# Adaptively normalised multi-head attention with rotary positions and gated residual output

A Trainium2 kernel in raw Bass, and a series of changes to it. Each change is traced through the code, then its result is given.

The kernel normalises and modulates x tiles of 128 rows, projects them to q, k and v as split high and low F32R products, and writes the attention output through a gate onto the residual. A loop over steps `s`, one per group of four heads, overlaps the scores of group `s` with the projection of tile `s + 6` and the output projection of an older tile. The tensor engine writes eight PSUM banks named `SA`, `SM`, `MB`, `O` and `Y`, the scalar engine takes exponentials and makes copies, the vector engine makes maxima, low parts and gated rows, and the Pool engine rotates, scales and issues accumulating DMAs over the keys. Each engine has its own instruction stream, and the streams are ordered only by counted semaphores that are incremented on completion and waited for with `wait_ge`.

## The inputs

The reference program's inputs, by name, type and shape:

~~~text
x: float32 [16, 512, 512]
cond_1024: float32 [16, 512]
L0_cond_position: float32 [512, 8, 2]
L0_cond_mod_w: float32 [512, 1536]
L0_cond_mod_b: float32 [1536]
L0_cond_w_qkv: float32 [512, 1536]
L0_cond_w_out: float32 [512, 512]
L0_cond_q_norm_w: float32 [32]
L0_cond_k_norm_w: float32 [32]
~~~

## The kernel

This version passes the check below. Parts that the changes do not touch are left out, as marked.

~~~python
from contextlib import ExitStack
import concourse.bass as bass
from concourse import mybir
ALU = mybir.AluOpType
ACT = mybir.ActivationFunctionType
AX = mybir.AxisListType
F32 = mybir.dt.float32
F32R = mybir.dt.float32r
P = 128
NEWTON = 4
FIRST_TILES = ((0, 1), (1, 4), (4, 6))
FT = 6
def cond_attention_kernel(nc, x, cond, position, mod_w, mod_b, w_qkv, w_out, q_norm_w, k_norm_w, out):
    NB, T, D = x.shape
    E = q_norm_w.shape[0]
    H = D // E
    TT = T // P
    DT = D // P
    HG = P // E
    NG = H // HG
    R = E // 2
    PAIRS = R // 2
    EPS = 1e-6
    SCALE = float(E) ** -0.5
    NT = NB * TT
    NS = NB * NG
    assert TT == 4 and DT == 4 and HG == 4 and NG == 4 and NT == NS
    LAST = NS - 1
    mod_rows = nc.dram_tensor("mod_rows", (NB, 3 * D), F32, kind="Internal").ap()
    x_t = x.rearrange("b (t p) d -> b t p d", p=P)
    out_t = out.rearrange("b (t p) d -> b t p d", p=P)
    def tile(n):
        return 0 <= n < NT
    def group(g):
        return 0 <= g < NS
    def late(g):
        return group(g) and g > NT - 6
    homes, spare = [(0, 1, 2, 3)], TT
    for g in range(1, NS):
        b = homes[-1]
        if g < NS - NG:
            homes.append((b[1], b[3], b[0], b[2]))
        else:
            homes.append((spare, b[1], b[3], b[0]))
            spare = b[2]
    def raw_count(n, j):
        return 1 + n + 2 * j if n < 2 else 2 * n + j + 1
    with ExitStack() as ctx:
        def sb(name, shape, dt=F32):
            return ctx.enter_context(nc.sbuf_tensor(name, shape, dt))
        def sem(name):
            return ctx.enter_context(nc.semaphore(name))
        wqkv_hi = sb("wqkv_hi", [P, DT, 3 * D], F32R)
        wqkv_lo = sb("wqkv_lo", [P, DT, 3 * D], F32R)
# ... lines 55 to 91 left out
        SA = ctx.enter_context(nc.psum_tensor("SA", [P, 2, 512], F32))
        SM = ctx.enter_context(nc.psum_tensor("SM", [P, 2, 512], F32))
        MB = ctx.enter_context(nc.psum_tensor("MB", [P, 2, 512], F32))
        O = ctx.enter_context(nc.psum_tensor("O", [P, 512], F32))
        Y = ctx.enter_context(nc.psum_tensor("Y", [P, 512], F32))
# ... lines 97 to 150 left out
        mod_sb = oT_rows[0:NB, 1:4, :]
        sel_first = gated[:, P:2 * P]
        sel = gated[:, 2 * P:2 * P + NB]
        wout_raw = probs[:, 3]
        w_mean = gated[:, 0:DT * 2 * H].rearrange("p (j c h) -> p j c h", j=2, c=DT)
        pos_sb = xres[:, 0:TT * R].rearrange("p (t c) -> p t c", t=TT)
        norm_w = xres[:, TT * R:TT * R + 2 * E].rearrange("p (j e) -> p j e", j=2)
        first_x = [xin[:, 0, :], xin[:, 1, :], vals[:, 0, 2, :], vals[:, 0, 3, :]]
        last_gated = [rows[:, 0, t, 0, :] for t in range(TT)]
        last_res = [shift_scale[:, 0, :], shift_scale[:, 1, :], rows[:, 0, 2, 1, :], rows[:, 0, 3, 1, :]]
        last_hi = [hT_hi[:, i].rearrange("p c t -> p (c t)") for i in range(2)] + [qk_hi[:, 0, j, :] for j in range(2)]
        last_lo = [hT_lo[:, i].rearrange("p c t -> p (c t)") for i in range(2)] + [qk_lo[:, 0, j, :] for j in range(2)]
        last_banks = [MB[:, 1, :], Y[:], SM[:, 1, :], SA[:, 0, :]]
        def x_rows(n):
            return first_x[n] if n < TT else xin[:, n % 2, :]
        def x_bank(n):
            return Y[:] if FT <= n < FT + 5 else SA[:, 1, :]
        def x_buffers(n):
            if n < 2:
                return tuple(a[:, 1, n, :].rearrange("p (c t) -> p c t", c=DT) for a in (qk_hi, qk_lo))
            return hT_hi[:, n % 2], hT_lo[:, n % 2]
        def group_out(g):
            return oT[:, :, g % NG, :] if (g // NG) % 2 else oT[:, g % NG, :, :]
        def tile_out(n):
            return oT[:, n % TT, :, :] if (n // TT) % 2 else oT[:, :, n % TT, :]
        def key_probs(g, t):
            if homes[g][t] == TT:
                return rows[:, 0, 0:2].rearrange("p t j n -> p (t j) n")
            return probs[:, homes[g][t]]
        def head_rows(i):
            return slice(E * i, E * (i + 1))
        def qm_bank(i):
            return SM[:, i, :] if i < 2 else MB[:, i - 2, :]
        def s_bank(i):
            return SA[:, i, :] if i < 2 else SM[:, i - 2, :]
        block = ctx.enter_context(nc.Block())
        @block.sync
        def _(sp):
# ... lines 189 to 193 left out
            def load_weight(j):
                sp.dma_start(w_raw[j], w_qkv[:, j * D:(j + 1) * D].rearrange("(c p) n -> p c n", p=P)
                             ).then_inc(ld_w[j], 16)
            def load_modulation(j):
                sp.dma_start(modw_raw[j], mod_w[:, j * D:(j + 1) * D].rearrange("(c p) n -> p c n", p=P)
                             ).then_inc(ld_mod[j], 16)
            def load_bias(j):
                sp.dma_start(bias_rows[j][0:E, :], mod_b[j * D:(j + 1) * D].rearrange("(a n) -> a n", a=1)
                             .to_broadcast([E, D])).then_inc(ld_modb[j], 16)
            def load_first(n):
                sp.dma_start(x_rows(n), x_t[0, n]).then_inc(ld_first[n], 16)
            load_modulation(1)
            load_modulation(0)
# ... lines 207 to 221 left out
            def load_x(n):
                sp.wait_ge(xT_done, n - 3 if n < TT + 2 else n - 1)
                sp.dma_start(xin[:, n % 2, :], x_t[n // TT, n % TT]).then_inc(ld_x[n % 2], 16)
            def load_gate(b):
                if b > 0:
                    sp.wait_ge(y_gated, TT * b)
                sp.dma_start(gate[:], mod_rows[b:b + 1, 2 * D:3 * D].to_broadcast([P, D])).then_inc(ld_gate, 16)
            def load_shift_scale(b):
                sp.wait_ge(x_norm, TT * b)
                sp.dma_start(shift_scale[:].rearrange("p j n -> p (j n)"),
                             mod_rows[b:b + 1, 0:2 * D].to_broadcast([P, 2 * D])).then_inc(ld_ss, 16)
            def load_residual(n):
                if n == 0:
                    sp.wait_ge(tables_ready, 1)
                else:
                    sp.wait_ge(st_y, 16 * n)
                sp.dma_start(xres[:], x_t[n // TT, n % TT]).then_inc(ld_res, 16)
            def store(n):
                sp.wait_ge(res_added, n + 1)
                sp.dma_start(out_t[n // TT, n % TT], xres[:]).then_inc(st_y, 16)
# ... lines 242 to 253 left out
            for s in range(LAST + 1):
# ... lines 255 to 258 left out
                if s == LAST:
                    sp.wait_ge(qkT_done, 2 * (NS - NG))
                    for t in range(TT):
                        sp.dma_start(last_res[t], x_t[NB - 1, t]).then_inc(ld_last[t], 16)
                if s - 5 >= 0:
                    store(s - 5)
# ... lines 265 to 270 left out
            for t in range(TT):
                sp.wait_ge(last_added[t], 1)
                sp.dma_start(out_t[NB - 1, t], last_res[t]).then_inc(st_y, 16)
            sp.wait_ge(st_y, 16 * NT)
        @block.tensor
        def _(pe):
            def transpose_x(n):
                pe.wait_ge(x_norm, n + 1)
                if n > 0:
                    pe.wait_ge(h_hi, n)
                    pe.wait_ge(h_lo, n)
                if FT <= n < FT + 5:
                    pe.wait_ge(v_out, n - 1)
                elif n >= FT:
                    pe.wait_ge(s_exp, 2 * (TT * (n - FT) + 1) + 2)
                for k in range(DT):
                    mm = pe.transpose(x_bank(n)[:, k * P:(k + 1) * P], x_rows(n)[:, k * P:(k + 1) * P], ident[:])
                mm.then_inc(xT_done, 1)
            def begin_projection(n, j, bank, count):
                x_hi, _ = x_buffers(n)
                cols = slice(j * D, (j + 1) * D)
                pe.wait_ge(h_hi, n + 1)
                for k in range(count):
                    pe.matmul(bank, x_hi[:, k, :], wqkv_hi[:, k, cols], start=(k == 0), stop=False)
            def project(n, j, bank, begun=0):
                x_hi, x_lo = x_buffers(n)
                cols = slice(j * D, (j + 1) * D)
                pe.wait_ge(h_hi, n + 1)
                if n < 2:
                    pe.wait_ge(w_high[j], 1)
                for k in range(begun, DT):
                    pe.matmul(bank, x_hi[:, k, :], wqkv_hi[:, k, cols], start=(k == 0), stop=False)
                pe.wait_ge(h_lo, n + 1)
                for k in range(DT):
                    pe.matmul(bank, x_lo[:, k, :], wqkv_hi[:, k, cols], start=False, stop=False)
                if n < 2:
                    pe.wait_ge(w_low[j], 1)
                for k in range(DT):
                    mm = pe.matmul(bank, x_hi[:, k, :], wqkv_lo[:, k, cols], start=False, stop=(k == DT - 1))
                mm.then_inc((q_done, k_done, v_done)[j], 1)
            def project_out(n, bank, first, last):
                for m in range(first, last):
                    g, (o, w) = m // 3, ((o_hi, wout_hi), (o_hi, wout_lo), (o_lo, wout_hi))[m % 3]
                    mm = pe.matmul(bank, o[:, g, :], w[:, g, :], start=(m == 0), stop=(m == 11))
                if last == 12:
                    mm.then_inc(y_done, 1)
            def project_last(t, first, last):
                bank = last_banks[t]
                for g in range(first, last):
                    for i, (o, w) in enumerate(((last_hi, wout_hi), (last_hi, wout_lo), (last_lo, wout_hi))):
                        mm = pe.matmul(bank, o[g][:, t * P:(t + 1) * P], w[:, g, :],
                                       start=(g == 0 and i == 0), stop=(g == NG - 1 and i == 2))
                if last == NG:
                    mm.then_inc(y_done, 1)
            def transpose_qk(g, j):
                b, i = g // NG, g % NG
                if i == 0:
                    pe.wait_ge(rope_step, 6 * (TT * b + 3) + 3 * (j + 1))
                if g == 0:
                    pe.wait_ge(v_out, TT)
                elif j == 0:
                    pe.wait_ge(max_out, 2 * TT * g)
                for t in range(TT):
                    mm = pe.transpose(MB[:, j, t * P:(t + 1) * P], rows[:, b % 2, t, j, i * P:(i + 1) * P], ident[:])
                mm.then_inc(qkT_done, 1)
            def scores_by_query(g, t):
# ... lines 337 to 343 left out
                if g > 0:
                    pe.wait_ge(s_exp, 2 * (n - TT) + 1)
                cols = slice(t * P, (t + 1) * P)
                for i in range(HG):
                    r = head_rows(i)
                    mm = pe.matmul(qm_bank(i), qk_hi[r, g % 2, 0, cols], qk_hi[r, g % 2, 1, :], start=True, stop=True)
                mm.then_inc(qm_done, 1)
            def scores_by_query_half(g, t, half):
                n = TT * g + t
                if t == 0 and half == 0:
                    pe.wait_ge(qk_low, 2 * g + 2)
                pe.wait_ge(max_out, 2 * n + half)
                cols = slice(t * P, (t + 1) * P)
                for i in range(2):
                    r = head_rows(2 * half + i)
                    mm = pe.matmul(MB[:, i, :], qk_hi[r, g % 2, 0, cols], qk_hi[r, g % 2, 1, :], start=True, stop=True)
                mm.then_inc(qm_half, 1)
            def transpose_c(g):
                pe.wait_ge(max_out, 2 * TT * (g + 1))
                if g > 0:
                    pe.wait_ge(s_exp, 2 * TT * g)
                else:
                    pe.wait_ge(raw_out, raw_count(5, 1))
                for t in range(TT):
                    mm = pe.transpose(SA[:, 0, t * P:(t + 1) * P].bitcast(F32R), cst[:, t, :], ident_r[:])
                mm.then_inc(cT_done, 1)
            def scores_by_key(g, t):
                n = TT * g + t
                if t == 0:
                    pe.wait_ge(cT_out, g + 1)
                    if g == 0:
                        pe.wait_ge(h_hi, 6)
                        pe.wait_ge(h_lo, 6)
                if n > 0:
                    pe.wait_ge(s_exp, 2 * n)
                if t == 0 or (group(g + 1) and not late(g + 1)):
                    pe.wait_ge(max_out, 2 * (n + TT - 1) + 1)
                if t == 2 and g >= 5 and tile(g + 6):
                    pe.wait_ge(h_hi, g + 7)
                    pe.wait_ge(h_lo, g + 7)
                cols = slice(t * P, (t + 1) * P)
                ring = g % 2
                for a, c in ((qk_hi, qk_hi), (qk_hi, qk_lo), (qk_lo, qk_hi)):
                    for i in range(HG):
                        r = head_rows(i)
                        pe.matmul(s_bank(i), a[r, ring, 1, cols], c[r, ring, 0, :],
                                  start=(a is qk_hi and c is qk_hi), stop=False)
                for i in range(HG):
                    r = head_rows(i)
                    mm = pe.matmul(s_bank(i), ones_r[r, :], cT[r, :], start=False, stop=True)
                mm.then_inc(s_done, 1)
            def weigh_values(g, t):
                n = TT * g + t
                b = g // NG
                pe.wait_ge(s_exp, 2 * n + 2)
                pe.wait_ge(v_out, TT * b + t + 1)
                if t == 0:
                    if g > 0:
                        pe.wait_ge(o_out, g)
                    else:
                        pe.wait_ge(gate_out, 1)
                for i in range(HG):
                    h = HG * (g % NG) + i
                    mm = pe.matmul(O[head_rows(i), :], vals[:, b % 2, t, E * h:E * (h + 1)],
                                   key_probs(g, t)[:, i, :],
                                   start=(t == 0), stop=(t == TT - 1), skip_group_check=True)
                mm.then_inc(pv_step, 1)
            def add_over_keys(g):
                if late(g):
                    pe.wait_ge(first_added, 16 * (g + 1))
                    pe.wait_ge(second_added, 16 * (g + 1))
                else:
                    pe.wait_ge(keys_summed, g + 1)
                parts = (0, 2) if late(g) else (2,)
                for t in parts:
                    for i in range(HG):
                        mm = pe.matmul(Y[head_rows(i), :], ones_r[:, 0:E].bitcast(F32),
                                       key_probs(g, t)[:, i, :],
                                       start=(t == parts[0]), stop=(t == 2), skip_group_check=True)
                mm.then_inc(ones_done, 1)
            def add_last_sums(t):
                for i in range(HG):
                    mm = pe.matmul(MB[head_rows(i), 0, :], ones_r[:, 0:E].bitcast(F32),
                                   key_probs(LAST, t)[:, i, :],
                                   start=(t == 0), stop=(t == 3), skip_group_check=True)
                if t == 3:
                    mm.then_inc(ones_done, 1)
            pe.wait_ge(consts, 5)
            pe.wait_ge(silu_ready, 1)
            for c in range(DT):
                mm = pe.transpose(SA[:, 0, c * NB:(c + 1) * NB], silu_sb[:, c * P:(c + 1) * P], ident[0:NB, 0:NB])
            mm.then_inc(siluT_done, 1)
            def modulation_parts(j, bank):
                pe.wait_ge(ld_mod[j], 16)
                for c in range(DT):
                    mm = pe.matmul(bank[head_rows(c), :], siluT[:, c, :], modw_raw[j][:, c, :],
                                   start=True, stop=True, skip_group_check=True)
                mm.then_inc(mod_partial, 1)
            pe.wait_ge(siluT_ready, 1)
            modulation_parts(1, SM[:, 1, :])
# ... lines 444 to 448 left out
            for j in (1, 0):
                pe.matmul(SM[0:NB, j, :], sel, parts_sb[:, j, :], start=True, stop=True).then_inc(mod_product, 1)
            transpose_x(0)
            project(0, 0, Y[:])
# ... lines 453 to 459 left out
            project(1, 1, MB[:, 0, :])
            pe.wait_ge(v_out, 1)
            project(2, 0, MB[:, 1, :])
            transpose_x(3)
# ... lines 464 to 496 left out
            for s in range(LAST + 1):
# ... lines 498 to 525 left out
                if n >= 0:
                    pe.wait_ge(o_high, n + 1)
                    pe.wait_ge(sum_ln, s - 1)
                    if tile(s + 4):
                        pe.wait_ge(v_out, s + 5)
                    if n == 0:
                        pe.wait_ge(wout_low, 1)
                    if s == LAST:
                        pe.wait_ge(y_gated, NT - TT - 1)
                    project_out(n, Y[:], 0, 2)
                if late(s + 1):
# ... lines 537 to 544 left out
                if n >= 0:
                    project_out(n, Y[:], 4, 12)
                scores_by_key(s, 2)
                if late(s + 1):
                    scores_by_query_half(s + 1, 2, 0)
                if s > 0:
                    if n >= 0:
                        pe.wait_ge(y_gated, n + 1)
                    else:
                        pe.wait_ge(h_hi, s + 7)
                        pe.wait_ge(h_lo, s + 7)
                    add_over_keys(s - 1)
                weigh_values(s, 1)
                if s == LAST:
                    add_last_sums(1)
                    pe.wait_ge(last_low, 2)
                    project_last(0, 0, 2)
                if late(s + 1):
                    scores_by_query_half(s + 1, 2, 1)
                elif group(s + 1):
                    scores_by_query(s + 1, 2)
                if tile(s + 6):
                    if s > 0:
                        pe.wait_ge(sum_ln, s)
                    else:
                        pe.wait_ge(h_lo, s + 7)
                    project(s + 6, 0, Y[:])
                scores_by_key(s, 3)
                if late(s + 1):
                    scores_by_query_half(s + 1, 3, 0)
                weigh_values(s, 2)
                if s == LAST:
                    add_last_sums(2)
                    pe.wait_ge(sum_ln, LAST)
                    project_last(1, 0, 2)
                if tile(s + 6):
# ... lines 581 to 586 left out
                if s == LAST - 1:
                    pe.wait_ge(o_low, NT - TT - 1)
                    pe.wait_ge(sum_ln, s)
                    project_out(NT - TT - 2, Y[:], 0, 12)
# ... lines 591 to 598 left out
            project_last(3, 0, 3)
            pe.wait_ge(last_low, NG)
            for t in range(TT):
                project_last(t, 3, 4)
        @block.scalar
        def _(act):
            act.preload_act_table_set("natural_log_exp_and_others")
            act.wait_ge(ld_cond, 16)
            act.activation(silu_sb, cond_sb, ACT.Exp, scale=-1.0).then_inc(cond_exp, 1)
            def weight_high(j):
                act.activation(wqkv_hi[:, :, j * D:(j + 1) * D], w_raw[j], ACT.Copy).then_inc(w_high[j], 1)
            def x_high(n):
                act.wait_ge(xT_done, n + 1)
                if n > 3:
                    act.wait_ge(v_done, n - 1)
                act.activation(x_buffers(n)[0].rearrange("p c t -> p (c t)"), x_bank(n), ACT.Copy
                               ).then_inc(h_hi, 1)
            def guess_first_roots(m):
                a, b = FIRST_TILES[m]
                if m == 0:
                    act.wait_ge(stats_set, 2)
                act.wait_ge(first_stat[m], 2 * (b - a))
                act.activation(first_rstd[:, a:b], first_stats[:, a:b, 1], ACT.Ln, bias=eps[:]
                               ).then_inc(first_ln[m], 1)
                act.wait_ge(first_ln[m], 1)
                act.activation(first_rstd[:, a:b], first_rstd[:, a:b], ACT.Exp, scale=-0.5
                               ).then_inc(first_guess[m], 1)
            def guess_roots(n):
                if n >= FT and tile(n):
                    act.wait_ge(x_stats, 2 * (n - FT) + 2)
                act.wait_ge(ss_done, 2 * (n - 1))
                if n > FT:
                    act.wait_ge(x_norm, min(n, NT))
                if n > 2:
                    act.wait_ge(qk_norm, n - 2)
                act.activation(ln_var[:], stats[:, 1:], ACT.Ln, bias=eps[:]).then_inc(root_ln, 1)
                act.wait_ge(root_ln, n - 1)
                act.activation(rstd[:], ln_var[:], ACT.Exp, scale=-0.5).then_inc(root_guess, 1)
            def move_qk(n, j, bank):
                b, t = n // TT, n % TT
                act.wait_ge((q_done, k_done)[j], n + 1)
                if t == 0 and j == 0:
                    if b > 1:
                        act.wait_ge(qkT_done, 2 * NG * (b - 1))
                    elif b == 1:
                        act.wait_ge(mod_partial, 2)
                act.activation(rows[:, b % 2, t, j, :], bank, ACT.Copy).then_inc(raw_out, 1)
            def square(n, j):
                act.wait_ge(raw_out, raw_count(n, j))
                if n > 0 or j > 0:
                    act.wait_ge(ss_done, 2 * n + j)
                act.activation(squares[:], rows[:, (n // TT) % 2, n % TT, j, :], ACT.Square, scale=SCALE
                               ).then_inc(squared, 1)
            def move_v(n, bank):
                b, t = n // TT, n % TT
                act.wait_ge(v_done, n + 1)
                if n == 0:
                    act.wait_ge(parts_out, 2)
                elif n < TT:
                    act.wait_ge(xT_done, 4)
                elif n == TT:
                    act.wait_ge(w_low[2], 1)
                if b > 1:
                    act.wait_ge(pv_step, TT * (NG * (b - 2) + 3) + t + 1)
                act.activation(vals[:, b % 2, t, :], bank, ACT.Copy).then_inc(v_out, 1)
            def move_c(g):
                act.wait_ge(cT_done, g + 1)
                if g > 0:
                    act.wait_ge(s_done, TT * g)
                act.activation(cT[:], SA[:, 0, :], ACT.Copy).then_inc(cT_out, 1)
            def high_qk(g, j):
                act.wait_ge(qkT_done, 2 * g + j + 1)
                if g == 1:
                    act.wait_ge(v_done, 2)
                elif g > 1:
                    act.wait_ge(s_done, TT * (g - 1))
                if g == 0 and j == 0:
                    act.wait_ge(pass_set, 1 + HG)
                act.activation(qk_hi[:, g % 2, j, :], MB[:, j, :], ACT.Copy, scale=pass_w[:, j:j + 1]
                               ).then_inc(qk_high, 1)
            def move_o(g):
                b = g // NG
                act.wait_ge(pv_step, TT * (g + 1))
                if g == 0:
                    act.wait_ge(st_gate, 16)
                if b > 0:
                    act.wait_ge(o_low, g - NG + 1)
                act.activation(group_out(g), O[:].rearrange("p (t n) -> p t n", t=TT), ACT.Copy).then_inc(o_out, 1)
            def output_high(n):
                act.wait_ge(o_scaled, NG * (n // TT + 1))
                if n > 0:
                    act.wait_ge(y_done, n)
                act.activation(o_hi[:], tile_out(n), ACT.Copy).then_inc(o_high, 1)
            def log_sums(g, sums):
                act.wait_ge(ones_done, g + 1)
                if g > 0:
                    act.wait_ge(o_scaled, g)
                else:
                    act.wait_ge(parts_out, 3)
                act.activation(sum_inv[:], sums, ACT.Ln).then_inc(sum_ln, 1)
            def inverse_sums(g):
                act.wait_ge(sum_ln, g + 1)
                act.activation(sum_inv[:], sum_inv[:], ACT.Exp, scale=-1.0).then_inc(sum_ready, 1)
            def key_exponentials(g, t, half):
                n = TT * g + t
                if half == 0:
                    act.wait_ge(s_done, n + 1)
                    if g >= NS - NG and t == 0:
                        act.wait_ge(qkT_done, 2 * (NS - NG))
                        act.wait_ge(ones_done, g - 1)
                    elif g >= NS - NG and t == 1:
                        act.wait_ge(pv_step, TT * (g - 1) + 2)
                        act.wait_ge(first_added, 16 * g)
                    elif g >= NS - NG and t == 2:
                        act.wait_ge(pv_step, TT * g)
                        act.wait_ge(second_added, 16 * g)
                    elif g >= NS - NG:
                        act.wait_ge(ones_done, g)
                    elif g > 0 and t == 0:
                        act.wait_ge(pv_step, TT * (g - 1) + 2)
                        act.wait_ge(first_added, 16 * g)
                    elif g > 0 and t == 1:
                        act.wait_ge(pv_step, TT * g)
                        act.wait_ge(second_added, 16 * g)
                    elif g > 0 and t == 2:
                        act.wait_ge(keys_summed, g)
                    elif g > 0:
                        act.wait_ge(ones_done, g)
                    elif t == 0:
                        act.wait_ge(w_low[0], 1)
                    elif t == 1:
                        act.wait_ge(w_low[1], 1)
                    elif t == 2:
                        act.wait_ge(mod_partial, 3)
                    else:
                        act.wait_ge(wout_low, 1)
                a = key_probs(g, t)
                if half == 0:
                    act.activation(a[:, 2:4, :], SM[:], ACT.Exp).then_inc(s_exp, 1)
                else:
                    act.activation(a[:, 0:2, :], SA[:], ACT.Exp).then_inc(s_exp, 1)
            guess_first_roots(0)
            for j in (1, 0):
                act.wait_ge(mod_first, 2 - j)
                act.activation(shift_scale[:, j, :], MB[:, j, :], ACT.Copy, bias=float(j)).then_inc(mod_out, 1)
            act.wait_ge(w_centred[0], 1)
            weight_high(0)
            x_high(0)
            for j in (1, 0):
                act.wait_ge(mod_product, 2 - j)
                act.activation(mod_sb[:, j, :], SM[0:NB, j, :], ACT.Copy, bias=float(j)).then_inc(mod_out, 1)
            guess_first_roots(1)
            act.wait_ge(ld_w[2], 16)
# ... lines 752 to 756 left out
            act.wait_ge(ld_wout, 16)
            act.activation(wout_hi[:], wout_raw, ACT.Copy).then_inc(wout_high, 1)
            square(0, 0)
            move_qk(1, 0, MB[:, 0, :])
# ... lines 761 to 841 left out
        def _(dve):
# ... lines 843 to 863 left out
            def modulation_sum(m, j, bank):
                dve.wait_ge(ld_modb[j], 16)
                dve.wait_ge(mod_partial, m + 1)
                dve.tensor_tensor(parts_sb[:, j, :], bank, bias_rows[j], ALU.add).then_inc(parts_out, 1)
            def first_statistics(m):
                a, b = FIRST_TILES[m]
                for n in range(a, b):
                    dve.wait_ge(*((ld_first[n], 16) if n < TT else (ld_x[n % 2], 16)))
                    dve.bn_stats(bn[:, n % TT, :], x_rows(n)).then_inc(first_stat[m], 1)
                dve.wait_ge(first_stat[m], b - a)
                for n in range(a, b):
                    dve.bn_aggr(first_stats[:, n, :], bn[:, n % TT, :]).then_inc(first_stat[m], 1)
            def first_inverse_roots(m):
                a, b = FIRST_TILES[m]
                half, work, root = half_var[:, a:b], newton[:, a:b], first_rstd[:, a:b]
                dve.wait_ge(first_stat[m], 2 * (b - a))
                dve.tensor_scalar(half, first_stats[:, a:b, 1], EPS, -0.5, ALU.add, ALU.mult
                                  ).then_inc(first_step[m], 1)
                dve.wait_ge(first_guess[m], 1)
                dve.tensor_tensor(work, root, root, ALU.mult).then_inc(first_step[m], 1)
                dve.wait_ge(first_step[m], 2)
                dve.tensor_tensor(work, work, half, ALU.mult).then_inc(first_step[m], 1)
                dve.wait_ge(first_step[m], 3)
                dve.scalar_tensor_tensor(root, work, 1.5, root, ALU.add, ALU.mult).then_inc(first_step[m], 1)
            def x_statistics(n):
                dve.wait_ge(ld_x[n % 2], 16 * ((n - TT) // 2 + 1))
                if n > FT:
                    dve.wait_ge(x_stats, 2 * (n - FT))
                dve.bn_stats(bn[:, 0, :], x_rows(n)).then_inc(x_stats, 1)
            def aggregate_x(n):
                dve.wait_ge(x_stats, 2 * (n - FT) + 1)
                if n > FT:
                    dve.wait_ge(x_norm, n)
                dve.bn_aggr(stats[:, 0:2], bn[:, 0, :]).then_inc(x_stats, 1)
            def square_sums(n, j):
                dve.wait_ge(squared, 2 * n + j + 1)
                if n > 0:
                    dve.wait_ge(newton_step, NEWTON * n)
                dve.tensor_reduce(stats[:, 2 + j * H:2 + (j + 1) * H],
                                  squares[:].rearrange("p (h e) -> p h e", e=E), AX.X, ALU.add
                                  ).then_inc(ss_done, 1)
            def inverse_roots(n):
                done = NEWTON * (n - 2)
                if n >= FT and tile(n):
                    dve.wait_ge(x_stats, 2 * (n - FT) + 2)
                dve.wait_ge(ss_done, 2 * (n - 1))
                if n > 2:
                    dve.wait_ge(newton_step, done)
                dve.tensor_scalar(half_var[:], stats[:, 1:], EPS, -0.5, ALU.add, ALU.mult).then_inc(newton_step, 1)
                dve.wait_ge(root_guess, n - 1)
                dve.tensor_tensor(newton[:], rstd[:], rstd[:], ALU.mult).then_inc(newton_step, 1)
# ... lines 915 to 919 left out
            def normalize_x(n):
                if n < FT:
                    dve.wait_ge(first_step[0 if n == 0 else 1 if n < TT else 2], NEWTON)
                    mean, scale = first_stats[:, n, 0:1], first_rstd[:, n:n + 1]
                else:
# ... lines 925 to 936 left out
            def normalize_qk(n):
                dve.wait_ge(newton_step, NEWTON * (n + 1))
                dve.wait_ge(squared, 2 * n + 2)
                qk = rows[:, (n // TT) % 2, n % TT, :, :].rearrange("p j (h e) -> p (j h) e", e=E)
                dve.tensor_tensor(qk, qk, rstd[:, 1:].unsqueeze(2).to_broadcast([P, 2 * H, E]), ALU.mult
                                  ).then_inc(qk_norm, 1)
            def x_low(n):
                dve.wait_ge(h_hi, n + 1)
                x_hi, x_lo = x_buffers(n)
                dve.tensor_tensor(x_lo.rearrange("p c t -> p (c t)"), x_bank(n),
                                  x_hi.rearrange("p c t -> p (c t)").bitcast(F32), ALU.subtract
                                  ).then_inc(h_lo, 1)
            def low_qk(g, j):
                dve.wait_ge(qk_high, 2 * g + j + 1)
                dve.scalar_tensor_tensor(qk_lo[:, g % 2, j, :], MB[:, j, :], pass_w[:, j:j + 1],
                                         qk_hi[:, g % 2, j, :].bitcast(F32), ALU.mult, ALU.subtract
                                         ).then_inc(qk_low, 1)
            def maxima(g, t):
                dve.wait_ge(qm_done, TT * g + t + 1)
                if t == 0 and g > 0:
                    dve.wait_ge(cT_done, g)
                heads = cst[:, t, :].rearrange("p (h e) -> p h e", e=E)
                for half, bank in enumerate((SM, MB)):
                    dve.tensor_reduce(heads[:, 2 * half:2 * half + 2, 0], bank[:], AX.X, ALU.max, negate=True
                                      ).then_inc(max_out, 1)
            def late_maxima(g, t, half):
                dve.wait_ge(qm_half, 2 * (TT * (g - (NT - 5)) + t) + half + 1)
                if t == 0 and half == 0:
                    dve.wait_ge(cT_done, g)
                heads = cst[:, t, :].rearrange("p (h e) -> p h e", e=E)
                dve.tensor_reduce(heads[:, 2 * half:2 * half + 2, 0], MB[:], AX.X, ALU.max, negate=True
                                  ).then_inc(max_out, 1)
            def sum_keys(g):
                dve.wait_ge(first_added, 16 * (g + 1))
                dve.wait_ge(second_added, 16 * (g + 1))
                total, part = (key_probs(g, t).rearrange("p h n -> p (h n)") for t in (2, 0))
                dve.tensor_tensor(total, total, part, ALU.add).then_inc(keys_summed, 1)
            def apply_gate(n, bank, to):
                dve.wait_ge(y_done, n + 1)
                if n % TT == 0:
                    dve.wait_ge(ld_gate, 16 * (n // TT + 1))
                if 0 < n < NT - TT:
                    dve.wait_ge(res_added, n)
                dve.tensor_tensor(to, bank, gate[:], ALU.mult).then_inc(y_gated, 1)
            def last_parts(g):
                dve.wait_ge(o_scaled, NS - NG + g + 1)
                if g == 0:
                    dve.wait_ge(v_done, NT)
                if g == 2:
                    dve.wait_ge(s_done, TT * (NS - 1))
                o = group_out(NS - NG + g)
                hi, lo = (a[g].rearrange("p (t n) -> p t n", t=TT) for a in (last_hi, last_lo))
                dve.tensor_copy(hi, o).then_inc(last_high, 1)
                dve.wait_ge(last_high, g + 1)
                dve.tensor_tensor(lo, o, hi.bitcast(F32), ALU.subtract).then_inc(last_low, 1)
            def weight_mean(j):
                dve.wait_ge(ld_w[j], 16)
                w = w_raw[j].rearrange("p c (h e) -> p c h e", e=E)
                dve.tensor_reduce(w_mean[:, j], w, AX.X, ALU.add).then_inc(w_step, 1)
                dve.wait_ge(w_step, 2 * j + 1)
                dve.tensor_scalar(w_mean[:, j], w_mean[:, j], 1.0 / E, None, ALU.mult).then_inc(w_step, 1)
            def weight_centre(j):
                dve.wait_ge(w_step, 2 * j + 2)
                w = w_raw[j].rearrange("p c (h e) -> p c h e", e=E)
                dve.tensor_tensor(w, w, w_mean[:, j].unsqueeze(3).to_broadcast([P, DT, H, E]), ALU.subtract
                                  ).then_inc(w_centred[j], 1)
            def weight_low(j):
                dve.wait_ge(w_high[j], 1)
                cols = slice(j * D, (j + 1) * D)
                dve.tensor_tensor(wqkv_lo[:, :, cols], w_raw[j], wqkv_hi[:, :, cols].bitcast(F32), ALU.subtract
                                  ).then_inc(w_low[j], 1)
# ... lines 1008 to 1022 left out
            def pass_weights():
                dve.wait_ge(ld_pass, 32)
                dve.tensor_scalar(pass_w[:, 0:1], pass_w[:, 0:1], SCALE, None, ALU.mult).then_inc(pass_set, 1)
                dve.wait_ge(pass_set, 1)
                for i in range(HG):
                    dve.memset(pass_w[E * i:E * i + R, :], 1.0).then_inc(pass_set, 1)
# ... lines 1029 to 1143 left out
            for t in range(TT):
                apply_gate(NT - TT + t, last_banks[t], last_gated[t])
                if t % 2:
                    dve.wait_ge(ld_last[t], 16)
                    dve.wait_ge(y_gated, NT - TT + t + 1)
                    dve.tensor_tensor(last_res[t], last_res[t], last_gated[t], ALU.add).then_inc(last_added[t], 1)
        @block.gpsimd
        def _(pool):
            pool.memset(ident[:], 0.0).then_inc(consts, 1)
            for rows_of_bias in bias_rows:
                pool.memset(rows_of_bias, 0.0).then_inc(bias_set, 1)
# ... lines 1155 to 1159 left out
            def rotate(n, j):
# ... lines 1161 to 1175 left out
                pool.wait_ge(rope_step, m + 2)
                pool.tensor_tensor(r[:, :, 0:R], r[:, :, 0:R], pair_part[:], ALU.add).then_inc(rope_step, 1)
            def add_residual(n):
                pool.wait_ge(y_gated, n + 1)
                pool.wait_ge(ld_res, 16 * (n + 1))
                pool.tensor_tensor(xres[:], xres[:], gated[:], ALU.add).then_inc(res_added, 1)
            def add_keys(g, t):
                pool.wait_ge(s_exp, 2 * (TT * g + t) + 2)
                pool.wait_ge(pv_step, TT * g + t)
                pool.dma_start(key_probs(g, t - 1).rearrange("p h n -> p (h n)"),
                               key_probs(g, t).rearrange("p h n -> p (h n)"), accum_op=ALU.add
                               ).then_inc(first_added if t == 1 else second_added, 16)
            def scale_o(g):
                o = group_out(g)
                pool.wait_ge(sum_ready, g + 1)
                pool.wait_ge(o_out, g + 1)
                pool.tensor_tensor(o, o, sum_inv[:].rearrange("p (t n) -> p t n", t=TT), ALU.mult
                                   ).then_inc(o_scaled, 1)
            def output_low(n):
                pool.wait_ge(o_high, n + 1)
                pool.tensor_tensor(o_lo[:], tile_out(n), o_hi[:].bitcast(F32), ALU.subtract).then_inc(o_low, 1)
# ... lines 1197 to 1225 left out
            for t in (0, 2):
                pool.wait_ge(ld_last[t], 16)
                pool.wait_ge(y_gated, NT - TT + t + 1)
                pool.tensor_tensor(last_res[t], last_res[t], last_gated[t], ALU.add).then_inc(last_added[t], 1)
_INS = ["x", "cond_1024", "L0_cond_position", "L0_cond_mod_w", "L0_cond_mod_b", "L0_cond_w_qkv",
        "L0_cond_w_out", "L0_cond_q_norm_w", "L0_cond_k_norm_w"]
def kernel(**inputs):
# ... lines 1233 to 1238 left out
    for name in _INS:
        a = _np.ascontiguousarray(inputs[name])
        arrays[f"in_{name}_dram"] = a
        args.append(nc.dram_tensor(f"in_{name}_dram", a.shape, _mybir.dt.from_np(a.dtype),
                                   kind="ExternalInput").ap())
    shape = tuple(inputs["x"].shape)
    args.append(nc.dram_tensor("out_0_dram", shape, _mybir.dt.float32, kind="ExternalOutput").ap())
# ... lines 1246 to 1249 left out
~~~

## The check

Each version is built for the chip and then run in the instruction-level simulator with its race detector on. The run must end, and the outputs must be finite and agree with the reference within bounds. A version can fail by a data race (a PSUM bank conflict among them), a semaphore race, a deadlock, NaN or inf, wrong values, a read of memory that it has not written, or a refusal by the build. The simulator fills memory that was never written with NaN and refuses most reads of bytes that still belong to an earlier tile.

## Change 1, to the kernel above

~~~diff
--- before.py
+++ after.py
@@ -163,8 +163,6 @@
         last_banks = [MB[:, 1, :], Y[:], SM[:, 1, :], SA[:, 0, :]]
         def x_rows(n):
             return first_x[n] if n < TT else xin[:, n % 2, :]
-        def x_bank(n):
-            return Y[:] if FT <= n < FT + 5 else SA[:, 1, :]
         def x_buffers(n):
             if n < 2:
                 return tuple(a[:, 1, n, :].rearrange("p (c t) -> p c t", c=DT) for a in (qk_hi, qk_lo))
@@ -279,12 +277,10 @@
                 if n > 0:
                     pe.wait_ge(h_hi, n)
                     pe.wait_ge(h_lo, n)
-                if FT <= n < FT + 5:
-                    pe.wait_ge(v_out, n - 1)
-                elif n >= FT:
-                    pe.wait_ge(s_exp, 2 * (TT * (n - FT) + 1) + 2)
+                if n - 6 >= 0:
+                    pe.wait_ge(s_exp, 2 * (TT * (n - 6) + 1) + 2)
                 for k in range(DT):
-                    mm = pe.transpose(x_bank(n)[:, k * P:(k + 1) * P], x_rows(n)[:, k * P:(k + 1) * P], ident[:])
+                    mm = pe.transpose(SA[:, 1, k * P:(k + 1) * P], x_rows(n)[:, k * P:(k + 1) * P], ident[:])
                 mm.then_inc(xT_done, 1)
             def begin_projection(n, j, bank, count):
                 x_hi, _ = x_buffers(n)
@@ -378,7 +374,7 @@
                     pe.wait_ge(s_exp, 2 * n)
                 if t == 0 or (group(g + 1) and not late(g + 1)):
                     pe.wait_ge(max_out, 2 * (n + TT - 1) + 1)
-                if t == 2 and g >= 5 and tile(g + 6):
+                if t == 2 and tile(g + 6):
                     pe.wait_ge(h_hi, g + 7)
                     pe.wait_ge(h_lo, g + 7)
                 cols = slice(t * P, (t + 1) * P)
@@ -551,8 +547,7 @@
                     if n >= 0:
                         pe.wait_ge(y_gated, n + 1)
                     else:
-                        pe.wait_ge(h_hi, s + 7)
-                        pe.wait_ge(h_lo, s + 7)
+                        pe.wait_ge(v_out, s + 5)
                     add_over_keys(s - 1)
                 weigh_values(s, 1)
                 if s == LAST:
@@ -567,7 +562,7 @@
                     if s > 0:
                         pe.wait_ge(sum_ln, s)
                     else:
-                        pe.wait_ge(h_lo, s + 7)
+                        pe.wait_ge(v_out, s + 5)
                     project(s + 6, 0, Y[:])
                 scores_by_key(s, 3)
                 if late(s + 1):
@@ -611,7 +606,7 @@
                 act.wait_ge(xT_done, n + 1)
                 if n > 3:
                     act.wait_ge(v_done, n - 1)
-                act.activation(x_buffers(n)[0].rearrange("p c t -> p (c t)"), x_bank(n), ACT.Copy
+                act.activation(x_buffers(n)[0].rearrange("p c t -> p (c t)"), SA[:, 1, :], ACT.Copy
                                ).then_inc(h_hi, 1)
             def guess_first_roots(m):
                 a, b = FIRST_TILES[m]
@@ -943,7 +938,7 @@
             def x_low(n):
                 dve.wait_ge(h_hi, n + 1)
                 x_hi, x_lo = x_buffers(n)
-                dve.tensor_tensor(x_lo.rearrange("p c t -> p (c t)"), x_bank(n),
+                dve.tensor_tensor(x_lo.rearrange("p c t -> p (c t)"), SA[:, 1, :],
                                   x_hi.rearrange("p c t -> p (c t)").bitcast(F32), ALU.subtract
                                   ).then_inc(h_lo, 1)
             def low_qk(g, j):
~~~

The change transposes every x tile into `SA[:, 1, :]` instead of sending five of them through `Y`, and moves the waits to match. Two things are to be checked: whether `SA[:, 1, :]` passes between `scores_by_key`, `transpose_x`, `x_high` and `x_low` only after its last reader has finished, and whether `v_out` at `s + 5` covers the last read of `Y` before `add_over_keys` or `project` overwrites it.

`scores_by_key(g, t)` writes `SA[:, 1, :]` through `s_bank(1)`, and `key_exponentials(g, t, 1)` reads it. `transpose_x(n)` with n >= 6 waits for `s_exp` at `2 * (TT * (n - 6) + 1) + 2`, which counts both halves of every tile through tile 1 of group n - 6; for n = 6 it is 4. `x_high(n)` reads after `xT_done` n + 1 and `x_low(n)` after `h_hi` n + 1. `scores_by_key(n - 6, 2)` then waits for `h_hi` and `h_lo` at n + 1, now for every g with `tile(g + 6)`. Tile 5 is released by `h_hi` and `h_lo` 6 at g == 0, t == 0. Each new writer of the bank thus waits for the last reader.

The replaced transposes into `Y` belonged to steps 0 to 4, with n = s + 6, and were admitted to the bank by `pe.wait_ge(v_out, n - 1)`, which is s + 5. Those transposes and their two readers have left `Y`. `add_over_keys(s - 1)` for s = 1 to 4 and `project(6, 0, Y[:])` for s = 0 now wait for that same count, so they find `Y` released.

Verdict: it passes the check.

Result: the version passed the check.

## Change 2, on top of change 1

~~~diff
--- before.py
+++ after.py
@@ -35,14 +35,9 @@
         return 0 <= g < NS
     def late(g):
         return group(g) and g > NT - 6
-    homes, spare = [(0, 1, 2, 3)], TT
-    for g in range(1, NS):
-        b = homes[-1]
-        if g < NS - NG:
-            homes.append((b[1], b[3], b[0], b[2]))
-        else:
-            homes.append((spare, b[1], b[3], b[0]))
-            spare = b[2]
+    PROBS_RING = (0, 1, 3, 2)
+    def probs_buffer(g, t):
+        return PROBS_RING[(PROBS_RING.index(t) + g) % TT]
     def raw_count(n, j):
         return 1 + n + 2 * j if n < 2 else 2 * n + j + 1
     with ExitStack() as ctx:
@@ -157,7 +152,7 @@
         norm_w = xres[:, TT * R:TT * R + 2 * E].rearrange("p (j e) -> p j e", j=2)
         first_x = [xin[:, 0, :], xin[:, 1, :], vals[:, 0, 2, :], vals[:, 0, 3, :]]
         last_gated = [rows[:, 0, t, 0, :] for t in range(TT)]
-        last_res = [shift_scale[:, 0, :], shift_scale[:, 1, :], rows[:, 0, 2, 1, :], rows[:, 0, 3, 1, :]]
+        last_res = [rows[:, 0, t, 1, :] for t in range(TT)]
         last_hi = [hT_hi[:, i].rearrange("p c t -> p (c t)") for i in range(2)] + [qk_hi[:, 0, j, :] for j in range(2)]
         last_lo = [hT_lo[:, i].rearrange("p c t -> p (c t)") for i in range(2)] + [qk_lo[:, 0, j, :] for j in range(2)]
         last_banks = [MB[:, 1, :], Y[:], SM[:, 1, :], SA[:, 0, :]]
@@ -171,10 +166,6 @@
             return oT[:, :, g % NG, :] if (g // NG) % 2 else oT[:, g % NG, :, :]
         def tile_out(n):
             return oT[:, n % TT, :, :] if (n // TT) % 2 else oT[:, :, n % TT, :]
-        def key_probs(g, t):
-            if homes[g][t] == TT:
-                return rows[:, 0, 0:2].rearrange("p t j n -> p (t j) n")
-            return probs[:, homes[g][t]]
         def head_rows(i):
             return slice(E * i, E * (i + 1))
         def qm_bank(i):
@@ -401,7 +392,7 @@
                 for i in range(HG):
                     h = HG * (g % NG) + i
                     mm = pe.matmul(O[head_rows(i), :], vals[:, b % 2, t, E * h:E * (h + 1)],
-                                   key_probs(g, t)[:, i, :],
+                                   probs[:, probs_buffer(g, t), i, :],
                                    start=(t == 0), stop=(t == TT - 1), skip_group_check=True)
                 mm.then_inc(pv_step, 1)
             def add_over_keys(g):
@@ -414,13 +405,13 @@
                 for t in parts:
                     for i in range(HG):
                         mm = pe.matmul(Y[head_rows(i), :], ones_r[:, 0:E].bitcast(F32),
-                                       key_probs(g, t)[:, i, :],
+                                       probs[:, probs_buffer(g, t), i, :],
                                        start=(t == parts[0]), stop=(t == 2), skip_group_check=True)
                 mm.then_inc(ones_done, 1)
             def add_last_sums(t):
                 for i in range(HG):
                     mm = pe.matmul(MB[head_rows(i), 0, :], ones_r[:, 0:E].bitcast(F32),
-                                   key_probs(LAST, t)[:, i, :],
+                                   probs[:, probs_buffer(LAST, t), i, :],
                                    start=(t == 0), stop=(t == 3), skip_group_check=True)
                 if t == 3:
                     mm.then_inc(ones_done, 1)
@@ -698,23 +689,14 @@
                 n = TT * g + t
                 if half == 0:
                     act.wait_ge(s_done, n + 1)
-                    if g >= NS - NG and t == 0:
-                        act.wait_ge(qkT_done, 2 * (NS - NG))
-                        act.wait_ge(ones_done, g - 1)
-                    elif g >= NS - NG and t == 1:
-                        act.wait_ge(pv_step, TT * (g - 1) + 2)
-                        act.wait_ge(first_added, 16 * g)
-                    elif g >= NS - NG and t == 2:
-                        act.wait_ge(pv_step, TT * g)
-                        act.wait_ge(second_added, 16 * g)
-                    elif g >= NS - NG:
-                        act.wait_ge(ones_done, g)
-                    elif g > 0 and t == 0:
+                    if g > 0 and t == 0:
                         act.wait_ge(pv_step, TT * (g - 1) + 2)
                         act.wait_ge(first_added, 16 * g)
                     elif g > 0 and t == 1:
                         act.wait_ge(pv_step, TT * g)
                         act.wait_ge(second_added, 16 * g)
+                    elif g > 0 and t == 2 and late(g - 1):
+                        act.wait_ge(ones_done, g)
                     elif g > 0 and t == 2:
                         act.wait_ge(keys_summed, g)
                     elif g > 0:
@@ -727,11 +709,11 @@
                         act.wait_ge(mod_partial, 3)
                     else:
                         act.wait_ge(wout_low, 1)
-                a = key_probs(g, t)
+                a = probs_buffer(g, t)
                 if half == 0:
-                    act.activation(a[:, 2:4, :], SM[:], ACT.Exp).then_inc(s_exp, 1)
+                    act.activation(probs[:, a, 2:4, :], SM[:], ACT.Exp).then_inc(s_exp, 1)
                 else:
-                    act.activation(a[:, 0:2, :], SA[:], ACT.Exp).then_inc(s_exp, 1)
+                    act.activation(probs[:, a, 0:2, :], SA[:], ACT.Exp).then_inc(s_exp, 1)
             guess_first_roots(0)
             for j in (1, 0):
                 act.wait_ge(mod_first, 2 - j)
@@ -964,7 +946,7 @@
             def sum_keys(g):
                 dve.wait_ge(first_added, 16 * (g + 1))
                 dve.wait_ge(second_added, 16 * (g + 1))
-                total, part = (key_probs(g, t).rearrange("p h n -> p (h n)") for t in (2, 0))
+                total, part = (probs[:, probs_buffer(g, t)].rearrange("p h n -> p (h n)") for t in (2, 0))
                 dve.tensor_tensor(total, total, part, ALU.add).then_inc(keys_summed, 1)
             def apply_gate(n, bank, to):
                 dve.wait_ge(y_done, n + 1)
@@ -1177,8 +1159,8 @@
             def add_keys(g, t):
                 pool.wait_ge(s_exp, 2 * (TT * g + t) + 2)
                 pool.wait_ge(pv_step, TT * g + t)
-                pool.dma_start(key_probs(g, t - 1).rearrange("p h n -> p (h n)"),
-                               key_probs(g, t).rearrange("p h n -> p (h n)"), accum_op=ALU.add
+                pool.dma_start(probs[:, probs_buffer(g, t - 1)].rearrange("p h n -> p (h n)"),
+                               probs[:, probs_buffer(g, t)].rearrange("p h n -> p (h n)"), accum_op=ALU.add
                                ).then_inc(first_added if t == 1 else second_added, 16)
             def scale_o(g):
                 o = group_out(g)
~~~

The change replaces `homes` and its spare buffer with a four-slot `PROBS_RING`, simplifies the waits in `key_exponentials`, and places all of `last_res` in `rows`. Two things are to be checked: whether each slot of `probs` has lost its last matmul, DMA and `sum_keys` reader before `key_exponentials` rewrites it, and whether `rows[:, 0, t, 1, :]` is free once `qkT_done` reaches `2 * (NS - NG)`.

`PROBS_RING` gives group 0 the slots (0, 1, 2, 3), group 1 (1, 3, 0, 2), group 2 (3, 2, 1, 0) and group 3 (2, 0, 3, 1), then repeats. Group g therefore takes, for t = 0 to 3, the slots of tiles 1, 3, 0 and 2 of group g - 1. Tile 1 was last read by `weigh_values` and as DMA source: `pv_step` `TT * (g - 1) + 2` and `first_added` 16g. Tile 3 needs `pv_step` `TT * g` and `second_added` 16g. Tile 0 is read by `sum_keys(g - 1)`, hence `keys_summed` g, or after a late group by `add_over_keys(g - 1)` with parts (0, 2), hence `ones_done` g. Tile 2 is read by `add_over_keys(g - 1)`, hence `ones_done` g. These are the printed branches, one for each slot.

`key_probs` is gone, so no exponential lands in `rows`. `transpose_qk` adds two to `qkT_done` per group, so `2 * (NS - NG)` ends every read from batches before the last, which uses `rows[:, 1]` (the first kernel wrote exponentials to `rows[:, 0, 0:2]` while that batch still ran). `last_gated` has index 0 where `last_res` has 1, so the `ld_last` loads meet no live bytes.

Verdict: it passes the check.

Result: the version passed the check.

## Change 3, to the kernel above

~~~diff
--- before.py
+++ after.py
@@ -567,7 +567,7 @@
                     if s > 0:
                         pe.wait_ge(sum_ln, s)
                     else:
-                        pe.wait_ge(h_lo, s + 7)
+                        pe.wait_ge(v_out, s + 5)
                     project(s + 6, 0, Y[:])
                 scores_by_key(s, 3)
                 if late(s + 1):
@@ -611,7 +611,7 @@
                 act.wait_ge(xT_done, n + 1)
                 if n > 3:
                     act.wait_ge(v_done, n - 1)
-                act.activation(x_buffers(n)[0].rearrange("p c t -> p (c t)"), x_bank(n), ACT.Copy
+                act.activation(x_buffers(n)[0].rearrange("p c t -> p (c t)"), SA[:, 1, :], ACT.Copy
                                ).then_inc(h_hi, 1)
             def guess_first_roots(m):
                 a, b = FIRST_TILES[m]
~~~

The change makes `x_high` read `SA[:, 1, :]` for every tile and replaces the `h_lo` wait before the first `project(s + 6, 0, Y[:])` with one on `v_out`. Two things are to be checked: whether `x_high(n)` reads the bank that `transpose_x(n)` wrote and `x_low(n)` reads, and whether every reader of `Y` has finished when `project(6, 0, Y[:])` first writes it.

`transpose_x(6)` writes `x_bank(6)`, which is `Y[:]` because 6 lies in `FT <= n < FT + 5`, and `x_low(6)` reads the same `Y`. `x_high(6)` now reads `SA[:, 1, :]` instead. That bank belongs to `scores_by_key` through `s_bank(1)`. `scores_by_key(0, 2)` waits for `s_exp` 4 and `max_out` 11; its waits on `h_hi` and `h_lo` need `g >= 5` and are skipped. `s_exp` 4 covers the exponentials of tiles 0 and 1, but not the `x_high(6)` copy, which counts only on `h_hi`. PE can write `SA[:, 1, :]` while ACT reads it, a collision in one bank. The copy would also hold scores instead of x.

`project(6, 0, Y[:])` passes `v_out` 5 and, inside, `h_hi` 7. Its `h_lo` wait stands after the first product, while `x_low(6)` starts reading `Y` at that same `h_hi` 7. This is a second unordered pair. It comes later, because step 0 issues `scores_by_key(s, 2)` before `project(s + 6, 0, Y[:])`, so the conflict on `SA` is met first.

Verdict: it fails with a data race.

Result: the version failed with a data race.

~~~text
PsumBankConflict: PSUM bank conflict (core 0): PE WRITE(SA) and the earlier Activation READ(SA) both use PSUM bank 1, partitions 0-31, and nothing orders them: the earlier instruction is Activation instruction #71 and engine PE is only synchronized with Activation instructions through #70. Two engines may not access one 2048-byte PSUM bank within the same 32-partition quadrant at the same time, reads included and whether or not their bytes overlap (here partitions 0-127 on Activation and 0-127 on PE): the bank is one single-ported RAM per partition and the hardware does not arbitrate. On trn2 the NEFF runs to completion and NRT reports TRAINIUM_NC_ERROR_TYPE_PSUM_COLLISION (NRT_EXEC_COMPLETED_WITH_ERR, code 1004), a colliding read can return corrupted data and a colliding Activation or DVE write is mostly dropped; measured for every pairing of a PE write, an Activation read or write and a DVE read or write in one block, clean across quadrants and across banks. Order the two with a semaphore wait, or put them on different banks. (neuron-cc's scheduler fences such pairs, in a pass concourse does not run; Tile serializes the accesses to each PSUM bank.)
[cut]
~~~

## Change 4, on top of change 2

~~~diff
--- before.py
+++ after.py
@@ -689,7 +689,11 @@
                 n = TT * g + t
                 if half == 0:
                     act.wait_ge(s_done, n + 1)
-                    if g > 0 and t == 0:
+                    if g == NT - TT:
+                        act.wait_ge(v_done, NT)
+                    elif g > NT - TT:
+                        act.wait_ge(ones_done, g - 1)
+                    elif g > 0 and t == 0:
                         act.wait_ge(pv_step, TT * (g - 1) + 2)
                         act.wait_ge(first_added, 16 * g)
                     elif g > 0 and t == 1:
~~~

The change gives `key_exponentials` new waits in the last batch: `v_done` for the group `NT - TT`, and `ones_done` at `g - 1` for later groups. Two things are to be checked: whether these waits cover the last `weigh_values` and `add_keys` reads of each `probs` slot being rewritten, and whether the slot read by `add_over_keys(g - 1)` stays intact until `ones_done` reaches `g`.

`NT - TT` is a multiple of four, so `probs_buffer` gives group `NT - TT` the slots (0, 1, 2, 3) and the group before it (2, 0, 3, 1). Tile 0 of the new group therefore overwrites slot 0, which held tile 1 of the old one. `weigh_values` and the DMA of `add_keys(NT - TT - 1, 1)` read that tile. The matmul read is over, since `scores_by_key` of the new group follows it in PE order and the Trainium skill's TensorE page says that matmuls complete in order. The DMA ends with `first_added` at `16 * (NT - TT)`. The new branch asks only for `v_done` at `NT`, which counts value projections. The previous group's `t == 0` wait asked for 16 less. The exponential can overwrite slot 0 while the DMA still reads it.

`add_over_keys(g - 1)` reads tiles 0 and 2 of a late group and raises `ones_done` to g. Group g overwrites the slot of tile 0 at t = 2 with `v_done`, or `ones_done` at g - 1, behind it. This second fault lies later in ACT's order, so slot 0 breaks first.

Verdict: it fails with a data race.

Result: the version failed with a data race.

~~~text
RaceCondition: Single-core race (core 0)
WRITE(probs) without proper synchronization with prior op READ(probs) that updates first_added to 960, but this WRITE only waited on first_added >= 944. The prior op is SDMA packets on SWDGE queue 0 (qPoolDynamic) engines 0,1,2,3,4,5,6,7,8,9,10,11,12,13,14,15 (#118 on engine 0).
Prior Instruction I-23701 :  PL DMACopy wait:S[pv_step]>=237 out=[dt.float32@probs_set+4096:[[8192, 128], [1, 2048]]] in=[dt.float32@probs_set:[[8192, 128], [1, 2048]]] queue=qPoolDynamic mode=Copy oob_is_err=True cce_op=AluOpType.add single_packet=False ant_dge_precooked=False  update:S[first_added]+=16
[cut]
~~~

## Change 5, to the kernel above

~~~diff
--- before.py
+++ after.py
@@ -566,8 +566,6 @@
                 if tile(s + 6):
                     if s > 0:
                         pe.wait_ge(sum_ln, s)
-                    else:
-                        pe.wait_ge(h_lo, s + 7)
                     project(s + 6, 0, Y[:])
                 scores_by_key(s, 3)
                 if late(s + 1):
~~~

The change drops the tensor engine's `h_lo` wait before `project(s + 6, 0, Y[:])` in the step `s == 0`. Two things are to be checked: whether the remaining waits order the first matmul of `project(6, 0, Y[:])` after the read of `Y` by `x_low(6)`, and whether `project` reads the low part from `x_buffers(6)` only after `h_lo` has counted it.

`x_bank(6)` is `Y[:]`, since `FT` is 6. `x_high(6)` reads `Y` and raises `h_hi` to 7; `x_low(6)` waits for that 7, reads `Y` again for the subtraction and raises `h_lo` to 7. In step 0 the block with `add_over_keys` is skipped by `s > 0`, and `scores_by_key(0, 2)` skips its `h_lo` wait by `g >= 5`. With the branch deleted, `project(6, 0, Y[:])` starts with only `pe.wait_ge(h_hi, n + 1)`, also 7. Its first matmul has `start=True` and overwrites `Y`. So one increment of `h_hi` releases both the DVE read and the PE write of the same bank, and neither waits for the other. The Trainium skill's PSUM page says that such a pair is not arbitrated and that a colliding read can return wrong data.

Inside `project`, `pe.wait_ge(h_lo, n + 1)` stands before the loop that reads `x_lo`, so the low part is used only once it is counted. That wait comes after four matmuls into `Y`, too late for the bank: PE and DVE race on `Y`.

Verdict: it fails with a data race.

Result: the version failed with a data race.

~~~text
PsumBankConflict: PSUM bank conflict (core 0): PE WRITE(Y) and the earlier DVE READ(Y) both use PSUM bank 7, partitions 0-31, and nothing orders them: the earlier instruction is DVE instruction #148 and engine PE is only synchronized with DVE instructions through #147. Two engines may not access one 2048-byte PSUM bank within the same 32-partition quadrant at the same time, reads included and whether or not their bytes overlap (here partitions 0-127 on DVE and 0-127 on PE): the bank is one single-ported RAM per partition and the hardware does not arbitrate. On trn2 the NEFF runs to completion and NRT reports TRAINIUM_NC_ERROR_TYPE_PSUM_COLLISION (NRT_EXEC_COMPLETED_WITH_ERR, code 1004), a colliding read can return corrupted data and a colliding Activation or DVE write is mostly dropped; measured for every pairing of a PE write, an Activation read or write and a DVE read or write in one block, clean across quadrants and across banks. Order the two with a semaphore wait, or put them on different banks. (neuron-cc's scheduler fences such pairs, in a pass concourse does not run; Tile serializes the accesses to each PSUM bank.)
[cut]
~~~
